# A change to a kernel

A Trainium2 kernel in Tile. Each change is traced through the code before it is run; then its result is given, and at the end why.

## The inputs

From the reference program:

~~~python
kernel_name = 'mk_xattn_ffn_d2_seqx_r4_85f874'
~~~

The reference program's inputs, by name, type and shape:

~~~text
x: float32 [8, 100, 512]
ctx_512: float32 [8, 361, 128]
L0_xattn_Wq: float32 [512, 512]
L0_xattn_Wkv_expand: float32 [1024, 128]
L0_xattn_Wout: float32 [512, 512]
L0_ffn_Wg: float32 [8, 512]
L0_ffn_W1: float32 [8, 352, 512]
L0_ffn_W2: float32 [8, 352, 512]
L0_ffn_W3: float32 [8, 512, 352]
L1_xattn_Wq: float32 [2048, 512]
L1_xattn_w_kc_q: float32 [16, 128, 384]
L1_xattn_w_kc_kv: float32 [16, 128, 128]
L1_xattn_W_qr: float32 [16, 384, 64]
L1_xattn_W_kr: float32 [16, 128, 64]
L1_xattn_Wo: float32 [512, 2048]
L1_ffn_w_gate_up: float32 [2816, 512]
L1_ffn_w_down: float32 [512, 1408]
~~~

## The kernel

This version passes the check below. Parts that the changes do not touch are left out, as marked.

~~~python
import math
from contextlib import ExitStack
import numpy as np
import concourse.bass as bass
import concourse.tile as tile
from concourse import mybir
from concourse.bass import ds, ts
from concourse.masks import make_identity
from concourse._compat import with_exitstack
F32 = mybir.dt.float32
BF16 = mybir.dt.bfloat16
I32 = mybir.dt.int32
AF = mybir.ActivationFunctionType
ALU = mybir.AluOpType
AX = mybir.AxisListType
P = 128
B, S, D = 8, 100, 512
N = B * S
L, DC = 361, 128
KC = D // P
NT = (N + P - 1) // P
ROWS = [min(P, N - t * P) for t in range(NT)]
HALF = N // 2
NH0, HD0 = 16, 32
NE, HE = 8, 352
# ... lines 26 to 32 left out
NH1, R1, CQ = 16, 64, 384
LC, LP = 3, 121
NI = 1408
OT, IT = 2 * NI // P, NI // P
LN_EPS = 1e-5
QMAX, QEPS = 127.0, 1e-8
RND = 1.5 * 2.0**23
NEG = -1e30
@with_exitstack
def tile_kernel(
    ctx: ExitStack,
    tc: tile.TileContext,
    x, ctx_n, ctx_t, rope_cos, rope_sin,
    wq0, wkv0, wout0, wg, w12, w3,
    wq1, wkcq, wqr, wkr, wkckv, wo1, wgu, wdn,
    out,
):
    nc = tc.nc
    def open_pool(name, bufs=1, side="left"):
# ... lines 52 to 64 stand in the diff
        if turn[0] % 2:
            nc.vector.tensor_copy(dst, src)
        else:
            nc.scalar.copy(dst, src)
    ident = keep.tile([P, P], F32, tag="ident", name="ident")
    make_identity(nc, ident)
    ident_bf = keep.tile([P, P], BF16, tag="ident_bf", name="ident_bf")
    nc.vector.tensor_copy(ident_bf, ident)
    ln_eps = keep.tile([P, 1], F32, tag="ln_eps", name="ln_eps")
    nc.vector.memset(ln_eps, LN_EPS)
    SPARE = P
    x_rows = tc.dram_tile([N + P, W], F32, name="x_rows")
# ... lines 77 to 83 stand in the diff
        r = ROWS[t]
        stats = small.tile([P, 6], F32, tag="stats", name="stats")
        nc.vector.bn_stats(stats[:r], xs[t][:r])
        mv = small.tile([P, 2], F32, tag="mv", name="mv")
        nc.vector.bn_aggr(mv[:r], stats[:r])
        sd = small.tile([P, 1], F32, tag="sd", name="sd")
        nc.scalar.activation(sd[:r], mv[:r, 1:2], AF.Sqrt, bias=ln_eps[:r])
        return mv, sd
    def layernorm(t, xn=None, stats=None):
        r = ROWS[t]
        mv, sd = stats or norm_stats(t)
        rstd = small.tile([P, 1], F32, tag="rstd", name="rstd")
        nc.vector.reciprocal(rstd[:r], sd[:r])
        if xn is None:
            xn = rows.tile([P, D], F32, tag="xn", name="xn")
        nc.vector.tensor_scalar(
            xn[:r], xs[t][:r], mv[:r, 0:1], rstd[:r], ALU.subtract, ALU.mult
        )
        return xn
    def layernorm_transposed(xnT):
        for t, r in enumerate(ROWS):
            xn = layernorm(t)
            pt = bank().rearrange("p (c q) -> p c q", c=KC)
            for c in range(KC):
                nc.tensor.transpose(pt[:, c, :r], xn[:r, ts(c, P)], ident[:r, :r])
            evacuate(xnT[:, :, ds(t * P, r)], pt[:, :, :r])
    def scales(amax, scale):
        nc.vector.tensor_scalar(scale, amax, 1.0 / QMAX, QEPS, ALU.mult, ALU.max)
        r = amax.shape[0]
        inv = small.tile([P, 1], F32, tag="inv", name="inv")[:r]
        nc.vector.reciprocal(inv, scale)
        return inv
    def rounded(v, q, inv, tmp):
        nc.vector.tensor_scalar(tmp, v, inv, RND, ALU.mult, ALU.add)
        nc.vector.tensor_scalar(q, tmp, RND, None, ALU.subtract)
    def quantise(v, q, scale, tmp, r, n):
        amax = small.tile([P, 1], F32, tag="amax", name="amax")
        nc.vector.tensor_reduce(amax[:r], v, AX.X, ALU.max, apply_absolute_value=True)
        rounded(v, q, scales(amax[:r], scale), tmp)
    def turn_by_dma(dst, q):
        nc.sync.dma_start_transpose(dst, q)
# ... lines 125 to 127 left out
    at, close_at = open_pool("attn0")
# ... lines 129 to 137 left out
    ctx0 = ate.tile([P, B, S], F32, tag="ctx0", name="ctx0")
# ... lines 139 to 146 left out
    nc.sync.dma_start(ctx0[:, : B // 2], ctx_t[:, : B // 2, 0:S])
# ... lines 148 to 152 left out
    nc.sync.dma_start(ctx0[:, B // 2 :], ctx_t[:, B // 2 :, 0:S])
# ... lines 154 to 159 left out
    def fold_load(i, beside=False):
        if beside:
            wq_p = atw.tile([P, 2 * D], F32, tag="pT", name=f"wq_p{i}")
# ... lines 163 to 166 left out
        else:
            wq_p = fw.tile([P, 2, D], F32, tag="wq_p", name=f"wq_p{i}")
            kq_p = fw.tile([P, 2, CQ // P, P], F32, tag="kq_p", name=f"kq_p{i}")
            qr_p = fw.tile([P, 2, CQ // P, R1], F32, tag="qr_p", name=f"qr_p{i}")
# ... lines 171 to 176 left out
    mask = at.tile([S, 4, S], BF16, tag="mask", name="mask")
    nc.gpsimd.memset(mask, 0.0)
    nc.gpsimd.affine_select(
        out=mask, in_=mask, compare_op=ALU.is_ge, fill=NEG, base=0,
        pattern=[[0, 4], [-1, S]], channel_multiplier=1,
# ... lines 182 to 190 left out
    in_order = tc.manual_schedule(
        engines={mybir.EngineType.PE, mybir.EngineType.DVE, mybir.EngineType.Activation}
    )
    in_order.__enter__()
    def keys(h, o0=0, o1=KC):
        for o in range(o0, o1):
# ... lines 197 to 201 left out
            nc.scalar.copy(kT[:, o, ts(h, HALF)], pk[:, :HALF])
    def token_stats(mvs, t0, t1):
        for t in range(t0, t1):
            r = ROWS[t]
            stats = small.tile([P, 6], F32, tag="stats", name="stats")
            nc.vector.bn_stats(stats[:r], xs[t][:r])
            nc.vector.bn_aggr(mvs[:r, t, :], stats[:r])
    def token_scales(mvs, sds, rstds, t0, t1):
        nc.scalar.activation(sds[:, t0:t1], mvs[:, t0:t1, 1], AF.Sqrt, bias=ln_eps)
        nc.vector.reciprocal(rstds[:, t0:t1], sds[:, t0:t1])
    def token_norm(t):
        r = ROWS[t]
        xn = ate.tile([P, D], F32, tag="xn0", name=f"xn0_{t}", bufs=NT)
        nc.vector.tensor_scalar(
            xn[:r], xs[t][:r], mv0[:r, t, 0:1], rstd0[:r, t : t + 1], ALU.subtract, ALU.mult
        )
        return xn
    def token_columns(t, xn):
        r = ROWS[t]
        pt = bank().rearrange("p (c q) -> p c q", c=KC)
        for c in range(KC):
            nc.tensor.transpose(pt[:, c, :r], xn[:r, ts(c, P)], ident[:r, :r])
        nc.scalar.copy(xnT[:, :, ds(t * P, r)], pt[:, :, :r])
    def queries0(b, n, parts=(0, 1)):
        per = 4 // n
        if parts[0] == 0:
            qT = atw.tile([P, KC, n * S], F32, tag=f"qT{n}", name=f"qT{b}")
            for i in range(n):
                queries_of[b + i] = qT[:, :, ts(i, S)]
                halves_of[b + i] = qT
        qT = halves_of[b]
        for o0 in [per * i for i in parts if per * i < KC]:
            pq = bank()
            for o in range(o0, o0 + per):
                for c in range(KC):
                    nc.tensor.matmul(
                        pq[:, ds((o - o0) * n * S, n * S)], wq_sb[:, c, ts(o, P)],
                        xnT[:, c, ds(b * S, n * S)], start=(c == 0), stop=(c == KC - 1),
                    )
            nc.scalar.activation(
                qT[:, ds(o0, per), :], pq[:, : KC * S].rearrange("p (c q) -> p c q", c=per),
                AF.Copy, scale=1.0 / math.sqrt(HD0),
            )
    def context_values(b):
        pv = bank()
        nc.tensor.matmul(pv[:S], ctx0[:, b, :], wkv_sb[:, D:], start=True, stop=True)
        v = atw.tile([S, D], F32, tag="v", name=f"v{b}", bufs=4)
        nc.scalar.copy(v, pv[:S])
        return v
    def attn0_scores(b, qT):
        sc = [bank() for _ in range(4)]
        for j in range(4):
            nc.tensor.matmul(
                sc[j][:S, : 4 * S], ident_bf[:S, :S], mask.rearrange("p g k -> p (g k)"),
                start=True, stop=False,
            )
        for g in range(4):
            for j in range(4):
                nc.tensor.matmul(
                    sc[j][:S, ts(g, S)],
                    qT[ds(32 * j, 32), g, :], kT[ds(32 * j, 32), g, ts(b, S)],
                    start=False, stop=(g == 3),
                )
        s = atw.tile([S, NH0, S], F32, tag="s", name=f"s{b}")
        mx = atw.tile([S, NH0], F32, tag="mx", name="mx")
        sm = atw.tile([S, NH0], F32, tag="sm", name="sm")
        return sc, s, mx, sm
    def less_max(sc, s, mx, j):
        rows4 = sc[j][:S, : 4 * S].rearrange("p (g k) -> p g k", g=4)
        nc.vector.tensor_reduce(mx[:, ts(j, 4)], rows4, AX.X, ALU.max)
        nc.vector.tensor_tensor(
            s[:, ts(j, 4), :], rows4,
            mx[:, ts(j, 4)].unsqueeze(2).to_broadcast([S, 4, S]), ALU.subtract,
        )
    def exponentials(s, half):
        nc.scalar.activation(s[:, ts(half, 8), :], s[:, ts(half, 8), :], AF.Exp)
    def shares(s, sm, half):
        part = s[:, ts(half, 8), :]
        nc.vector.tensor_reduce(sm[:, ts(half, 8)], part, AX.X, ALU.add)
        rs = atw.tile([S, 8], F32, tag="rs", name="rs")
        nc.vector.reciprocal(rs, sm[:, ts(half, 8)])
        nc.gpsimd.tensor_tensor(part, part, rs.unsqueeze(2).to_broadcast([S, 8, S]), ALU.mult)
    def weights_columns(s):
        pT = atw.tile([S, NH0, S], F32, tag="pT", name="pT")
        for j in range(4):
            pt = bank()
            for g in range(4):
                nc.tensor.transpose(pt[:S, ts(g, S)], s[:, 4 * j + g, :], ident[:S, :S])
            nc.scalar.copy(
                pT[:, ts(j, 4), :], pt[:S, : 4 * S].rearrange("p (g k) -> p g k", g=4)
            )
        return pT
    def attn0_values(b, v, pT):
        po = bank()
        for g in range(4):
            for j in range(4):
                nc.tensor.matmul(
                    po[ds(HD0 * j, HD0), ts(g, S)], v[:, ts(4 * g + j, HD0)],
                    pT[:, 4 * j + g, :], start=True, stop=True,
                )
        nc.scalar.copy(
            oT[:, :, ts(b, S)], po[:, : KC * S].rearrange("p (c q) -> p c q", c=KC)
        )
    QD = D // 4
    def project_part(t, po, lhs, rhs, chunks, c0, c1):
        r = ROWS[t]
        for c in range(c0, c1):
            if r == P:
                nc.tensor.matmul(
                    po[:, :D], lhs[:, c, ds(t * P, r)], rhs[:, c, :],
                    start=(c == 0), stop=(c == chunks - 1),
                )
                continue
            for j in range(4):
                nc.tensor.matmul(
                    po[ds(r * j, r), :QD], lhs[:, c, ds(t * P, r)], rhs[:, c, ts(j, QD)],
                    start=(c == 0), stop=(c == chunks - 1),
                )
    def project_add(t, po):
# ... lines 321 to 324 left out
        for j in range(4):
            cols = xs[t][:r, ts(j, QD)]
            nc.vector.tensor_tensor(cols, po[ds(r * j, r), :QD], cols, ALU.add)
    def project_tile(t, lhs, rhs, chunks):
        po = bank()
# ... lines 330 to 347 left out
    def first_half(b, between=lambda: None):
        _, s, mx, sm = soft[b]
# ... lines 350 to 354 left out
    def second_half(b, between=lambda: None):
        _, s, _, sm = soft[b]
# ... lines 357 to 363 left out
    for _ in range(3):
# ... lines 365 to 382 left out
    pT = columns_of_weights(0)
    second_half(1)
    finish_batch(0, pT)
    for b in range(2, 6):
# ... lines 387 to 389 left out
        pT = columns_of_weights(b - 1)
# ... lines 391 to 425 left out
    def gate_tile(tag, dtype=F32):
        return gp.tile([P, NT, NE], dtype, tag=tag, name=tag)
    def gate_col(tag, dtype=F32):
# ... lines 429 to 432 left out
    before = gp.tile([P, P], BF16, tag="before", name="before")
# ... lines 434 to 465 left out
    cand, rest, nb = (gate_tile(n) for n in ("cand", "rest", "nb"))
    hot, tmp = (gp.tile([P, 2, NT, NE], F32, tag=n, name=n) for n in ("hot", "tmp"))
    slot, upper, lower = (
        gp.tile([P, 2, NT], F32, tag=n, name=n) for n in ("slot", "upper", "lower")
    )
# ... lines 471 to 483 left out
    def gate_columns(t0, t1):
        if t0 == 0:
            gate_in.append(at.tile([P, KC, N], F32, tag="kT", name="gT"))
        xT = gate_in[0][:, :, ds(t0 * P, sum(ROWS[t0:t1]))]
        for t in range(t0, t1):
# ... lines 489 to 492 left out
            dst = xT[:, :, ds((t - t0) * P, r)]
# ... lines 494 to 498 left out
    def gate_scores(t0, t1, xT, between=lambda: None):
        n = sum(ROWS[t0:t1])
        parts = at.tile([P, n], F32, tag=f"parts{t0}", name=f"parts{t0}")
        for n0 in range(0, n, 512):
# ... lines 503 to 509 left out
            copy = nc.vector.tensor_copy if t0 else nc.scalar.copy
# ... lines 511 to 547 left out
        for r, c0, c1 in ((P, t0, full), (ROWS[-1], full, t1)):
# ... lines 549 to 558 left out
    def give_slots(t0, t1):
        g = slice(t0, t1)
        pr = bank()
        cols = slice(t0 * NE, t1 * NE)
# ... lines 563 to 655 left out
        pt = bank()
# ... lines 657 to 660 left out
    po = bank()
    project_part(2, po, oT, wout_sb, KC, 0, 2)
    pT = columns_of_weights(5)
# ... lines 664 to 669 left out
    po = bank()
    project_part(3, po, oT, wout_sb, KC, 0, 2)
    pT = columns_of_weights(6)
# ... lines 673 to 683 left out
    pT = columns_of_weights(7)
# ... lines 685 to 694 left out
    po = bank()
# ... lines 696 to 700 left out
    turned.append(at.tile([P, sum(ROWS[:5])], F32, tag="parts0", name="turned2")[:, : 2 * P])
# ... lines 702 to 739 left out
    for n, some in enumerate((first_group, both[:, 5, :], both[:, 6, :])):
# ... lines 741 to 751 left out
    def gather(e, tiles):
        got = []
# ... lines 754 to 767 left out
        for i, (_, n) in enumerate(SLOTS)
    ]
    slots = {0: gather(0, first_rows)}
# ... lines 771 to 784 left out
    sw = qw.tile([P, OT + KC], F32, tag="sw", name="sw")
    xT_first = qw.tile([P, KC, 2 * P], F32, tag="wkr", name="xT_first")
    def load_gate_up(n, pool=None):
        w = rows.tile([P, D], F32, tag="xn", name=f"gu{n}") if pool else qin.tile(
            [P, D], F32, tag="gu", name=f"gu{n}", bufs=GB
        )
        nc.sync.dma_start(w, wgu[ts(n, P), :])
        return n, w
# ... lines 793 to 796 left out
    def quantise_gate_up(n, w, pool=None):
        q = (pool or qin).tile([P, D], BF16, tag="gu_q", name=f"gu_q{n}", bufs=2 if pool else GB)
        quantise(w, q, sw[:, n : n + 1], w, P, D)
        return n, q
    def turn_gate_up(n, q):
        turn_by_dma(w1q[:, :, ts(n, P)], q)
# ... lines 803 to 832 left out
    spills = nc.values_load(
        spilt[0:1, 0:1], min_val=0, max_val=1,
        engines=[
# ... lines 836 to 839 left out
    with tc.If(spills > 0, preferred_fallthrough_block=True):
# ... lines 841 to 873 left out
        with tc.For_i(0, NE, 1, hint_engines=()):
# ... lines 875 to 886 left out
            with tc.For_i(0, NT, 1, hint_engines=()):
# ... lines 888 to 897 left out
                for m, (m0, mr) in enumerate(HCH):
                    pw = bank()
                    ups = [(0, UP[m], mr)] if m < 2 else [(0, UP64, 64), (64, HE, 32)]
                    for j, cols in enumerate(([(0, m0, mr)], ups)):
                        for to, at_col, n in cols:
                            for c in range(KC):
                                nc.tensor.matmul(
                                    pw[ds(to, n), ds(j * P, P)], w12_e[:, c, ds(at_col, n)],
# ... lines 906 to 909 left out
                    nc.vector.tensor_tensor(hT[:mr, m, :], s[:mr], pw[:mr, ds(P, P)], ALU.mult)
                py = bank()
                for m, (m0, mr) in enumerate(HCH):
# ... lines 913 to 916 left out
                nc.vector.tensor_scalar(y_t, py[:, :D], g_t, None, ALU.mult)
                nc.gpsimd.indirect_dma_start(
                    out=x_acc, out_offset=bass.IndirectOffsetOnAxis(ap=at_x, axis=0),
                    in_=y_t, in_offset=None, compute_op=ALU.add,
                )
                nc.vector.tensor_scalar(at_x, at_x, P, None, ALU.add)
                nc.vector.tensor_scalar(at_g, at_g, P, None, ALU.add)
# ... lines 924 to 929 left out
    def choices(e, got):
        gates = []
        for i, (xg, _) in enumerate(got):
            n = SLOTS[i][1]
            one = ffw.tile([P, 1], F32, tag="one", name=f"one{e}_{i}", bufs=4)[:n]
            nc.vector.tensor_scalar(one, xg[:, D + 2 : D + 3], float(NE - e), None, ALU.is_equal)
            gate = ffw.tile([P, 1], F32, tag="gate", name=f"gate{e}_{i}", bufs=4)[:n]
            nc.vector.scalar_tensor_tensor(
                gate, xg[:, D : D + 1], one, xg[:, D + 1 : D + 2], ALU.mult, ALU.add
            )
            place = small.tile([P, 1], I32, tag="place", name=f"place{e}_{i}")[:n]
            nc.vector.tensor_copy(place, xg[:, D + 3 :])
            gates.append((gate, place))
        return gates
    def columns_of(e, got):
        xgT = ffw.tile([P, KC, CAP], F32, tag="xgT", name=f"xgT{e}")
        for i, (s0, n) in enumerate(SLOTS):
            pt = bank().rearrange("p (c q) -> p c q", c=KC)
            for c in range(KC):
                nc.tensor.transpose(pt[:, c, :n], got[i][0][:, ts(c, P)], ident[:n, :n])
            if i % 2:
                nc.vector.tensor_copy(xgT[:, :, ds(s0, n)], pt[:, :, :n])
            else:
                nc.scalar.copy(xgT[:, :, ds(s0, n)], pt[:, :, :n])
# ... lines 954 to 956 left out
    def load_wo(*heads):
        for i in heads:
            if i > 4:
                wo_w = fw.tile([P, 2, D], F32, tag="wq_p", name=f"wo{i}")
                kv_w = fw.tile([P, 2, CQ // P, R1], F32, tag="qr_p", name=f"wk{i}")
                kv_w = kv_w.rearrange("p j c r -> p j (c r)")[:, :, :DC]
            else:
                n = 2 * (D + DC)
# ... lines 965 to 978 left out
    slots[1] = gather(1, second_rows)
    behind_slots = tc.issue_after(slots[1][-1][1])
    behind_slots.__enter__()
    gate_up_in = [load_gate_up(gate_up_left.pop(0)) for _ in range(GB)]
    down_in = load_down(0)
    in_order = tc.manual_schedule(
        engines={mybir.EngineType.PE, mybir.EngineType.DVE, mybir.EngineType.Activation}
    )
    in_order.__enter__()
# ... lines 988 to 992 left out
    for e in range(NE):
        w12_e, w3_e = experts.pop(e)
        xgT = turned
        hT = ffw.tile([P, 3, CAP], F32, tag="hT", name=f"hT{e}")
        def products(po, cols, c0=0, c1=KC):
            for c in range(c0, c1):
                nc.tensor.matmul(
                    po, w12_e[:, c, cols], xgT[:, c, :], start=(c == c0), stop=(c == c1 - 1)
                )
        def gate_and_up(m):
# ... lines 1003 to 1005 left out
            if m < 2:
# ... lines 1007 to 1009 left out
                nc.vector.tensor_tensor(hT[:, m, :], s, pw[:, ds(CAP, CAP)], ALU.mult)
                return
            products(pw[:, :CAP], ds(m0, P))
            for half in range(2):
                products(
                    pw[ds(64 * half, 64), ds(CAP, CAP)], ds(UP64, 64), 2 * half, 2 * half + 2
                )
            nc.scalar.activation(s[:mr], pw[:mr, :CAP], AF.Silu)
            nc.vector.tensor_tensor(hT[64:mr, m, :], s[64:mr], pw[mr:, :CAP], ALU.mult)
            up = ffw.tile([64, CAP], F32, tag="up", name="up", bufs=1)
            nc.vector.tensor_copy(up, pw[:64, ds(CAP, CAP)])
            nc.vector.tensor_tensor(up, up, pw[64:, ds(CAP, CAP)], ALU.add)
            nc.vector.tensor_tensor(hT[:64, m, :], s[:64], up, ALU.mult)
        slots.pop(e)
# ... lines 1024 to 1041 left out
        if e == KC + 1:
            behind_expert = tc.issue_after(last_in[0].ins)
            behind_expert.__enter__()
            load_wo(5, 6, 7)
            behind_expert.__exit__(None, None, None)
        if e + 1 < NE:
            gates_next = choices(e + 1, slots[e + 1])
        py = [bank() for _ in range(HC)]
# ... lines 1050 to 1061 left out
        for i in range(HC):
            gate, place = gates[i]
            n = SLOTS[i][1]
            y = rows.tile([P, D], F32, tag="xn", name=f"y{e}_{i}")[:n]
            if i % 2:
                nc.vector.tensor_scalar(y, py[i][:n], gate, None, ALU.mult)
            else:
                nc.scalar.activation(y, py[i][:n], AF.Copy, scale=gate)
            d = nc.gpsimd.indirect_dma_start(
                out=x_acc, out_offset=bass.IndirectOffsetOnAxis(ap=place[:, 0:1], axis=0),
                in_=y, in_offset=None, compute_op=ALU.add,
            )
            tc.declare_no_dep(
                d.ins, group=f"expert{e}", reason="a token has one slot at most of an expert"
            )
            tc.add_to_no_dep_group(f"expert{e}", d.ins)
        gates = gates_next
    behind_slots.__exit__(None, None, None)
# ... lines 1080 to 1083 left out
    for t, r in enumerate(ROWS):
        rows_in = nc.sync.dma_start(xs[t][:r], x_acc[ds(t * P, r), :])
    vo, close_vo = open_pool("wvo")
    wvo = vo.tile([P, NH1, D], F32, tag="wvo", name="wvo")
    def value_weights(i, heads=range(2)):
        wo_w, kv_w = wo_in[i]
        for j in heads:
            pw = bank()
            nc.tensor.matmul(pw[:, :D], kv_w[:, j, :], wo_w[:, j, :], start=True, stop=True)
            if j or i > 4:
                nc.scalar.copy(wvo[:, 2 * i + j, :], pw[:, :D])
            else:
                nc.vector.tensor_copy(wvo[:, 2 * i + j, :], pw[:, :D])
    def columns_of_norm(t, xn):
        r = ROWS[t]
        pt = bank().rearrange("p (c q) -> p c q", c=KC)
        for c in range(KC):
            nc.tensor.transpose(pt[:, c, :r], xn[:r, ts(c, P)], ident[:r, :r])
# ... lines 1102 to 1106 left out
    for t in range(2):
        first_stats.append(norm_stats(t))
# ... lines 1109 to 1111 left out
    for t, copy in enumerate((nc.vector.tensor_copy, nc.scalar.copy)):
        copy(xT_first[:, :, ts(t, P)], columns_of_norm(t, normed.pop(0)))
# ... lines 1114 to 1117 left out
    kvp, close_kvp = open_pool("context", bufs=2)
    ctxT = a1.tile([P, NH1, N], F32, tag="ctxT", name="ctxT")
    qr = ctxT[:, NH1 // 2 :, :]
    rot, close_rot = open_pool("rotation", bufs=3, side="right")
    xp, close_xp = open_pool("attn1_x", bufs=2, side="right")
    cos_sb = rot.tile([LP, LC, DC], F32, tag="cos", name="cos_sb", bufs=1)
    sin_sb = rot.tile([LP, LC, DC], F32, tag="sin", name="sin_sb", bufs=1)
    behind_rows = tc.issue_after(rows_in.ins)
    behind_rows.__enter__()
    nc.sync.dma_start(cos_sb, rope_cos)
    nc.sync.dma_start(sin_sb, rope_sin)
    behind_rows.__exit__(None, None, None)
    def context_in(b):
        kv = rot.tile([LP, LC, DC], F32, tag="kv", name=f"kv{b}")
        for c in range(LC):
            nc.sync.dma_start(kv[:, c, :], ctx_n[b, ds(c * (LP - 1), LP), :])
        return kv
    contexts = [context_in(b) for b in range(3)]
    for b in range(B):
        kv = contexts.pop(0)
        kvr = rot.tile([LP, LC, DC], F32, tag="turned", name=f"turned{b}", bufs=2)
        low, high = slice(0, DC // 2), slice(DC // 2, DC)
        nc.gpsimd.tensor_tensor(kvr, kv, cos_sb, ALU.mult)
# ... lines 1141 to 1163 stand in the diff
    def token_norms(tiles):
        if not normed:
            for t in tiles:
                xn = xp.tile([P, D], F32, tag="xn", name=f"xn2_{t}", bufs=3)
                normed.append(layernorm(t, xn))
    def token_rows(tiles):
        xT = xp.tile([P, KC, sum(ROWS[t] for t in tiles)], F32, tag="xT", name=f"xT2_{tiles[0]}")
        for t in tiles:
            r = ROWS[t]
            pt = columns_of_norm(t, normed.pop(0))
            nc.scalar.copy(xT[:, :, ds((t - tiles[0]) * P, r)], pt[:, :, :r])
        return xT
    xT_next = xT_first
    for g, tiles in enumerate(GROUPS):
# ... lines 1178 to 1180 left out
        more = g + 1 < len(GROUPS)
        if more:
            token_norms(GROUPS[g + 1])
        else:
            nc.scalar.activation(most, ln_eps, AF.Exp)
        for p0 in range(0, NH1 // 2, per):
            pq = bank()[:, : per * n].rearrange("p (i q) -> p i q", i=per)
            for i in range(per):
                for c in range(KC):
                    nc.tensor.matmul(
                        pq[:, i, :], wqf[:, c, ts(p0 + i, P)], xT[:, c, :],
                        start=(c == 0), stop=(c == KC - 1),
                    )
            if p0 == 4 and more:
                xT_next = token_rows(GROUPS[g + 1])
            evacuate(qr[:, ds(p0, per), ds(tiles[0] * P, n)], pq)
    in_order.__exit__(None, None, None)
    behind_rows = tc.issue_after(rows_in.ins)
    behind_rows.__enter__()
# ... lines 1200 to 1343 stand in the diff
    f2w, close_f2w = open_pool("ffn1w", bufs=2)
    pt = bank()
    nc.tensor.transpose(pt[: OT + KC, :P], sw, ident)
    swT = f2.tile([OT + KC, P], F32, tag="swT", name="swT")
    nc.scalar.copy(swT, pt[: OT + KC, :P])
    nc.sync.dma_start(scale_row, swT)
    swb = f2.tile([P, (OT + KC) * P], F32, tag="swb", name="swb")
    nc.sync.dma_start(
        swb, scale_row.rearrange("n p -> (n p)").unsqueeze(0).to_broadcast([P, (OT + KC) * P])
    )
    swb4 = f2.tile([P, 2, 3 * P], F32, tag="swb4", name="swb4")
    for g in range(4):
        for j in range(2):
            first = j * NI + min(3 * P * g, NI - 3 * P)
# ... lines 1358 to 1362 left out
    def quantised_rows(t):
# ... lines 1364 to 1366 left out
        sx = small.tile([P, 1], F32, tag="sx", name="sx")
        quantise(xn[:r], q[:r], sx[:r], xn[:r], r, D)
        return sx, q
    def columns_of_rows(t, xq):
# ... lines 1371 to 1375 left out
        pt = bank(BF16).rearrange("p (c q) -> p c q", c=8)
        for c in range(KC):
            nc.tensor.transpose(pt[:, c, :r], xq[:r, ts(c, P)], ident_bf[:r, :r])
        nc.scalar.copy(xqT[:, :, :r], pt[:, :KC, :r])
        return xqT
    def hidden(t, sx, xqT, last=False, put_off=False):
# ... lines 1382 to 1386 left out
        def part_most(k):
            nc.vector.tensor_reduce(
                most_of[:r, k : k + 1], hid[:r, ds(512 * k, min(512, NI - 512 * k))], AX.X,
                ALU.max, apply_absolute_value=True,
            )
        for k, c0 in enumerate(range(0, NI, 512)):
            n = min(512, NI - c0)
            pg, pu = bank(), bank()
            for pw, off in ((pg, c0), (pu, NI + c0)):
# ... lines 1396 to 1401 left out
            nc.vector.scalar_tensor_tensor(
                g[:r, :n], pg[:r, :n], sx[:r], swb[:r, ds(c0, n)], ALU.mult, ALU.mult
# ... lines 1404 to 1406 left out
            nc.vector.scalar_tensor_tensor(
                u[:r, :n], pu[:r, :n], sx[:r], swb[:r, ds(NI + c0, n)], ALU.mult, ALU.mult
            )
            if last and k == 2:
                part_most(1)
                nc.vector.tensor_tensor(hid[:r, ds(c0, n)], g[:r, :n], u[:r, :n], ALU.mult)
            else:
                nc.gpsimd.tensor_tensor(hid[:r, ds(c0, n)], g[:r, :n], u[:r, :n], ALU.mult)
# ... lines 1415 to 1419 left out
        sh = small.tile([P, 1], F32, tag="sh", name="sh", bufs=8)
        amax = small.tile([P, 1], F32, tag="amax", name="amax")
        nc.vector.tensor_reduce(amax[:r], most_of[:r], AX.X, ALU.max)
        inv = scales(amax[:r], sh[:r])
        def to_integers():
            for cols in (slice(0, 8 * P), slice(8 * P, NI)) if last else (slice(0, NI),):
                rounded(hid[:r, cols], q[:r, cols], inv, hid[:r, cols])
# ... lines 1427 to 1432 left out
    def to_quarters(src, name):
        dst = f2w.tile([P, 1], F32, tag=name, name=name)
        for g in range(4):
            nc.vector.tensor_copy(dst[ds(R4 * g, R4)], src)
        return dst
    def hidden4(sx, xqT):
        sx4 = to_quarters(sx[:R4], "sx4")
        got = []
        for j in range(2):
# ... lines 1442 to 1450 left out
            nc.vector.scalar_tensor_tensor(
                v, pw[:, :GROUP], sx4, swb4[:, j, :], ALU.mult, ALU.mult
# ... lines 1453 to 1455 left out
            got.append(v)
        g, u = got
        nc.vector.tensor_tensor(g, g, u, ALU.mult)
        amax4 = f2w.tile([P, 1], F32, tag="amax4", name="amax4")
        nc.vector.tensor_reduce(amax4, g, AX.X, ALU.max, apply_absolute_value=True)
# ... lines 1461 to 1463 left out
        amax = small.tile([P, 1], F32, tag="amax", name="amax")
        nc.vector.tensor_reduce(amax[:R4], most_of, AX.X, ALU.max)
        sh = small.tile([P, 1], F32, tag="sh", name="sh", bufs=8)
        inv4 = to_quarters(scales(amax[:R4], sh[:R4]), "inv4")
# ... lines 1468 to 1470 left out
    def columns_of_hidden4(q):
        pt = bank(BF16).rearrange("p (c q) -> p c q", c=8)
# ... lines 1473 to 1475 left out
        nc.scalar.copy(hqT, pt[:, :3, :])
        return hqT
    def down4(t, hqT, sh):
        pd = bank()
        for i, (g, c) in enumerate(CHUNKS4):
# ... lines 1481 to 1486 left out
        for j in range(4):
            nc.vector.scalar_tensor_tensor(
                y[:R4, ts(j, QD)], pd[ds(R4 * j, R4), :QD], sh[:R4],
                swb[:R4, ds(OT * P + j * QD, QD)], ALU.mult, ALU.mult,
            )
        nc.vector.tensor_tensor(y[:R4], y[:R4], xs[t][:R4], ALU.add)
# ... lines 1493 to 1503 left out
    def down_part(pd, hqT, i0, i1, cols=slice(0, D)):
        for i in range(i0, i1):
            nc.tensor.matmul(
                pd[:, cols], hqT[:, i, :], w2q[:, i, cols], start=(i == 0), stop=(i == IT - 1)
            )
    def finish_rows(t, pd, sh, y=None, cols=slice(0, D)):
        if y is None:
            y = f2w.tile([P, D], F32, tag="y", name="y", bufs=4)
        scale = swb[:, OT * P :]
        nc.vector.scalar_tensor_tensor(
            y[:, cols], pd[:, cols], sh, scale[:, cols], ALU.mult, ALU.mult
        )
        nc.vector.tensor_tensor(y[:, cols], y[:, cols], xs[t][:, cols], ALU.add)
        nc.sync.dma_start(out[ts(t, P), cols], y[:, cols])
# ... lines 1518 to 1521 left out
        pd = bank()
        down_part(pd, hqT, 0, IT)
        finish_rows(t, pd, sh)
    rows_q, hidden_q, hidden_T = {}, {}, []
    idle = f2w.tile([P, 1], F32, tag="idle", name="idle", bufs=1)
    def finish(kept):
        while len(hidden_T) > kept:
            down(*hidden_T.pop(0))
    order = [NT - 1, *range(NT - 1)]
    for k, t in enumerate(order):
        lead = 11
        tail = k == NT - 1
        if k:
            last = order[k - 1]
# ... lines 1536 to 1542 stand in the diff
        if tail:
            in_order = tc.manual_schedule(
                engines={mybir.EngineType.PE, mybir.EngineType.DVE, mybir.EngineType.Activation}
            )
            in_order.__enter__()
        if k:
            hidden_q[last] = hidden(last, sx, xqT, put_off=tail)
        if tail:
            nc.scalar.activation(idle, ln_eps, AF.Sqrt)
        project_part(t, po, ctxT, wvo, NH1, lead, NH1)
        project_add(t, po)
        rows_q[t] = quantised_rows(t)
        if not tail:
            finish(3 if k < NT - 2 else 2)
    nc.scalar.activation(idle, ln_eps, AF.Silu)
    q, sh = hidden_q.pop(last)()
    hidden_T.append((last, columns_of_hidden(last, q), sh))
    waiting = [(*a, bank()) for a in hidden_T[:2]]
    down_part(waiting[0][3], waiting[0][1], 0, IT)
    down_part(waiting[1][3], waiting[1][1], 0, 8)
    sx, xq = rows_q.pop(t)
# ... lines 1564 to 1567 left out
    for a in hidden_T[2:]:
        waiting.append((*a, bank()))
        down_part(waiting[-1][3], waiting[-1][1], 0, IT)
    hqT = columns_of_hidden(t, q)
    for u, _, s, pd in waiting[1:]:
        finish_rows(u, pd, s)
    y = f2w.tile([P, D], F32, tag="y", name="y", bufs=4)
    for cols in (slice(0, D // 2), slice(D // 2, D)):
        pd = bank()
        down_part(pd, hqT, 0, IT, cols)
        finish_rows(t, pd, sh, y, cols)
    in_order.__exit__(None, None, None)
    close_f2w()
    close_f2()
# ... lines 1582 to 1587 stand in the diff
    freqs = np.arange(L, dtype=f)[:, None] * inv_freq[None, :]
    sin = np.repeat(np.sin(freqs), 2, axis=-1).astype(f)
    cos = np.repeat(np.cos(freqs), 2, axis=-1).astype(f)
    sin[:, : DC // 2] *= -1
    sin = np.roll(sin, DC // 2, axis=1)
    tables = []
    for a in (cos, sin):
        chunks = np.stack([a[c * (LP - 1) : c * (LP - 1) + LP] for c in range(LC)], axis=1)
        chunks[0, 1:] = 0
        tables.append(np.ascontiguousarray(chunks))
    return tables
def kernel(**inputs):
    import concourse.bacc as bacc
    from concourse.bass_utils import run_bass_kernel_spmd
    a = {k: np.asarray(v) for k, v in inputs.items()}
    cos, sin = _rope_tables()
    ordered = [
# ... lines 1605 to 1621 left out
        ("wkr", a["L1_xattn_W_kr"].reshape(NH1 // 2, 2, DC, R1).transpose(1, 3, 0, 2).reshape(P, NH1 // 2, DC)),
# ... lines 1623 to 1628 left out
    arrays, args = {}, []
    for name, v in ordered:
        v = np.ascontiguousarray(v)
        arrays[f"in_{name}"] = v
        args.append(
            nc.dram_tensor(f"in_{name}", v.shape, mybir.dt.from_np(v.dtype), kind="ExternalInput").ap()
        )
    out = nc.dram_tensor("out_y", (N, D), F32, kind="ExternalOutput").ap()
    with tile.TileContext(nc) as tc:
        tile_kernel(tc, *args, out)
    r = run_bass_kernel_spmd(nc, [arrays], core_ids=[0])
    return np.asarray(r.results[0]["out_y"]).reshape(B, S, D)
~~~

## The check

Each version is built for the chip and then run in the instruction-level simulator with its race detector on. The run must end, and the outputs must be finite and agree with the reference within bounds. A version can fail by a data race, a semaphore race, a deadlock, NaN or inf, wrong values, a read of memory that it has not written, or a refusal by the build. The simulator fills memory that was never written with NaN and refuses most reads of bytes that still belong to an earlier tile. Tile gives a tile its slot at its first write; tiles of one tag take their slots in the order in which the code first writes them, while other ready work may be reordered; a deadlock over slots is found when the kernel is built.

## Change 1, to the kernel above

~~~diff
--- before.py
+++ after.py
@@ -52,13 +52,22 @@
         guard = tc.tile_pool(name=name, bufs=bufs, side=side)
         pool = guard.__enter__()
         return pool, lambda: guard.__exit__(None, None, None)
-    psum = ctx.enter_context(tc.tile_pool(name="psum", bufs=8, space=bass.MemoryType.PSUM))
+    def open_banks(name, bufs):
+        guard = tc.tile_pool(
+            name=name, bufs=bufs, space=bass.MemoryType.PSUM, reuse_waits="tile"
+        )
+        pool = guard.__enter__()
+        return pool, lambda: guard.__exit__(None, None, None)
+    psum, close_psum = open_banks("psum", 8)
+    bank_pools, bank_turn = [psum], [0]
     keep = ctx.enter_context(tc.tile_pool(name="keep", bufs=1))
     small = ctx.enter_context(tc.tile_pool(name="small", bufs=4))
     rows = ctx.enter_context(tc.tile_pool(name="rows", bufs=2))
     def bank(dtype=F32):
         cols = 512 if dtype == F32 else 1024
-        return psum.tile([P, cols], dtype, tag="bank", name="bank")
+        bank_turn[0] += 1
+        pool = bank_pools[bank_turn[0] % len(bank_pools)]
+        return pool.tile([P, cols], dtype, tag="bank", name="bank")
     turn = [0]
     def evacuate(dst, src):
         turn[0] += 1
@@ -77,7 +86,7 @@
     x_acc = tc.dram_tile([NR + SPARE, D], F32, name="x_acc")
     x_all_rows = tc.dram_tile([NR, D], F32, name="x_all_rows")
     spilt_gates = tc.dram_tile([NE * NR, 1], F32, name="spilt_gates")
-    ctx_rot = tc.dram_tile([B, LP, LC, DC], F32, name="ctx_rot")
+    ctx_rot = tc.dram_tile([B, L, DC], F32, name="ctx_rot")
     scale_row = tc.dram_tile([OT + KC, P], F32, name="scale_row")
     xs = [keep.tile([P, D], F32, tag=f"x{t}", name=f"x{t}") for t in range(NT)]
     def norm_stats(t):
@@ -1141,23 +1150,47 @@
         nc.gpsimd.tensor_tensor(kv, kv, sin_sb, ALU.mult)
         for to, of in ((low, high), (high, low)):
             nc.gpsimd.tensor_tensor(kvr[:, :, to], kvr[:, :, to], kv[:, :, of], ALU.add)
-        nc.gpsimd.dma_start(ctx_rot[b], kvr)
+        nc.gpsimd.dma_start(ctx_rot[b, :LP], kvr[:, 0, :])
+        nc.gpsimd.dma_start(
+            ctx_rot[b, LP:].rearrange("(c p) d -> p c d", c=LC - 1), kvr[1:, 1:, :]
+        )
         if b + 3 < B:
             contexts.append(context_in(b + 3))
+    NB = (L + 31) // 32
+    NBH = NB // 2
+    LAST = L - 32 * (NB - 1)
+    LCH = [(0, LP), (LP, LP - 1), (2 * LP - 1, LP - 1)]
     context_load = [None]
     def context_rows(b):
         kvr = kvp.tile([LP, LC, DC], F32, tag="kvr", name=f"kvr{b}")
-        d = nc.sync.dma_start(kvr, ctx_rot[b])
-        context_load[0] = d.ins
+        nc.sync.dma_start(kvr[:, 0, :], ctx_rot[b, :LP])
+        nc.sync.dma_start(
+            kvr[: LP - 1, 1:, :], ctx_rot[b, LP:].rearrange("(c p) d -> p c d", c=LC - 1)
+        )
         return kvr
+    def context_blocks(b):
+        got = []
+        for h in range(2):
+            kv4 = kvp.tile([P, NBH, DC], F32, tag="kv4", name=f"kv4_{b}_{h}", bufs=3)
+            n = NBH - h
+            for g in range(4):
+                d = nc.sync.dma_start(
+                    kv4[ds(32 * g, 32), :n, :],
+                    ctx_rot[b, ds(32 * NBH * h, 32 * n)].rearrange("(j p) d -> p j d", p=32),
+                )
+                if h:
+                    d = nc.sync.dma_start(kv4[ds(32 * g, LAST), n, :], ctx_rot[b, L - LAST :])
+            context_load[0] = d.ins
+            got.append(kv4)
+        return got
     def context_columns(b, kvr):
         pt = bank()[:, : LC * LP].rearrange("p (c l) -> p c l", c=LC)
-        for c in range(LC):
-            nc.tensor.transpose(pt[:, c, :], kvr[:, c, :], ident[:LP, :LP])
+        for c, (_, n) in enumerate(LCH):
+            nc.tensor.transpose(pt[:, c, :n], kvr[:n, c, :], ident[:n, :n])
         kvT = kvp.tile([P, L], F32, tag="kvT", name=f"kvT{b}")
         nc.scalar.copy(kvT[:, :LP], pt[:, 0, :])
         nc.vector.tensor_copy(
-            kvT[:, LP:].rearrange("p (c l) -> p c l", c=LC - 1), pt[:, 1:, 1:]
+            kvT[:, LP:].rearrange("p (c l) -> p c l", c=LC - 1), pt[:, 1:, : LP - 1]
         )
         return kvT
     GROUPS = [(0, 1), (2, 3), (4, 5, 6)]
@@ -1200,144 +1233,206 @@
     wkr_sb = qw.tile([P, NH1 // 2, DC], F32, tag="wkr", name="wkr_sb")
     nc.sync.dma_start(wkr_sb, wkr)
     behind_rows.__exit__(None, None, None)
-    kvr = context_rows(0)
-    kvT = context_columns(0, kvr)
+    kvrs, kvTs = {0: context_rows(0)}, {}
+    kv4s = {0: context_blocks(0)}
+    kvTs[0] = context_columns(0, kvrs[0])
     close_xp()
     close_rot()
     close_fold()
     a1w, close_a1w = open_pool("attn1w", bufs=2)
     late_loads = [load_gate_up(OT - LATER + i, a1w) for i in range(2)]
+    close_psum()
+    psum, close_psum = open_banks("psum_scores", 4)
+    bank_pools[:] = [psum]
+    four, close_four = open_banks("psum_four", 1)
     HP = NH1 // 2
-    BROWS = NH1 * S
-    BTILES = [(k, P) for k in range(0, BROWS - P + 1, P)]
-    TAIL = len(BTILES) * P
-    TR = BROWS - TAIL
-    VC = 4 * S
-    def pair_tile(b):
-        return a1w.tile([P, 2, 2, HP * S], F32, tag="qe", name=f"qe{b}")
-    def queries(b, qe, parts):
-        for part in parts:
-            pe = [bank(), bank()]
-            for i in range(2):
-                for par in range(2):
-                    nc.tensor.matmul(
-                        pe[par][:, ts(i, 2 * S)], wkr_sb[ds(R1 * par, R1), 2 * part + i, :],
-                        qr[ds(R1 * par, R1), 2 * part + i, ds(b * S, 2 * S)],
-                        start=True, stop=True,
-                    )
-            for par, copy in ((0, nc.vector.tensor_copy), (1, nc.scalar.copy)):
-                copy(
-                    qe[:, :, par, ds(2 * part * S, 2 * S)].rearrange("p b (i q) -> p i b q", i=2),
-                    pe[par][:, : 4 * S].rearrange("p (i b q) -> p i b q", i=2, b=2),
-                )
-    def of_batch(qe, k):
-        return qe[:, k].rearrange("p a q -> p (a q)")
-    of_scores = []
-    def scores(pieces, r, odd):
+    SB = 32 * (S // 32)
+    SR = S - SB
+    TR = NH1 * SR
+    HT = 2 * (SB // 32)
+    EP = 32 * NB
+    es = [a1w.tile([P, EP], F32, tag=f"e{i}", name=f"e{i}", bufs=1) for i in range(4)]
+    for e in es:
+        nc.gpsimd.memset(e[:, L:], 0.0)
+    pairs = {}
+    def four_banks():
+        return four.tile([P, 4, 512], F32, tag="four", name="four")
+    def queries(b, h, copies):
+        if b not in pairs:
+            qe = a1w.tile([P, 2 * NH1 * S], F32, tag="qe", name=f"qe{b}")
+            pairs[b] = (
+                qe[:, : 2 * NH1 * SB].rearrange("p (b a h s g q) -> p b a h s g q", b=2, a=2, h=2, g=4, q=32),
+                qe[:, 2 * NH1 * SB :].rearrange("p (b a i q) -> p b a i q", b=2, a=2, q=SR),
+            )
+        squares_of, rest_of = pairs[b]
+        pe = four_banks().rearrange("p (a k) (i q) -> p a (k i) q", a=2, i=2)
+        for g in range(4):
+            for par in range(2):
+                nc.tensor.matmul(
+                    pe[:, par, g, : 2 * S], wkr_sb[ds(R1 * par, R1), 4 * h + g, :],
+                    qr[ds(R1 * par, R1), 4 * h + g, ds(b * S, 2 * S)], start=True, stop=True,
+                )
+        for k in range(2):
+            for par in range(2):
+                copies[par](
+                    squares_of[:, k, par, h].rearrange("p s g q -> p g s q"),
+                    pe[:, par, :, ds(k * S, SB)].rearrange("p g (s q) -> p g s q", q=32),
+                )
+            copies[1](rest_of[:, k, :, ts(h, 4), :], pe[:, :, :, ds(k * S + SB, SR)])
+    def of_batch(b):
+        return [part[:, b % 2] for part in pairs[b - b % 2]]
+    work = []
+    for b in range(B):
+        work += [(b, h, a, s) for h in range(2) for a in range(2) for s in range(SB // 32)]
+        if b % 2 == 0:
+            work.append((b, None, None, None))
+    first_of = {b: work.index((b, 0, 0, 0)) for b in range(B)}
+    state, squares = {}, {}
+    def scores(n):
+        b, h, a, s = work[n]
         ps = bank()
-        for to, qe, kvT, k0, n in pieces:
+        if h is None:
+            for k in range(2):
+                nc.tensor.matmul(
+                    ps[ds(TR * k, TR), :L], of_batch(b + k)[1].rearrange("p a i q -> p (a i q)"),
+                    kvTs[b + k], start=True, stop=True,
+                )
+        else:
             nc.tensor.matmul(
-                ps[ds(to, n), :L], qe[:, ds(k0, n)], kvT, start=True, stop=True
+                ps[:, :L], of_batch(b)[0][:, a, h, s].rearrange("p g q -> p (g q)"), kvTs[b],
+                start=True, stop=True,
             )
         nm = small.tile([P, 1], F32, tag="nm", name="nm")
-        d = nc.vector.tensor_reduce(nm[:r], ps[:r, :L], AX.X, ALU.max, negate=True)
-        of_scores.append(d.ins)
-        e = a1w.tile([P, L], F32, tag="e", name="e", bufs=4)
+        nc.vector.tensor_reduce(nm, ps[:, :L], AX.X, ALU.max, negate=True)
+        e = es[n % 4]
         sm = small.tile([P, 1], F32, tag="sm1", name="sm1")
-        nc.scalar.activation(e[:r], ps[:r, :L], AF.Exp, bias=nm[:r], accum_out=sm[:r])
+        nc.scalar.activation(e[:, :L], ps[:, :L], AF.Exp, bias=nm, accum_out=sm)
+        state[n] = e, sm
+    def scaled(n):
+        e, sm = state[n]
         rs = small.tile([P, 1], F32, tag="rs1", name="rs1")
-        nc.vector.reciprocal(rs[:r], sm[:r])
-        (nc.vector if odd else nc.gpsimd).tensor_scalar_mul(e[:r], e[:r], rs[:r])
-        return e
-    def weights_transposed(e, into, r):
-        pt = bank()[:, : LC * P].rearrange("p (c q) -> p c q", c=LC)
-        for c in range(LC):
-            nc.tensor.transpose(pt[:LP, c, :r], e[:r, ds(c * (LP - 1), LP)], ident[:r, :r])
-        for dst, c0, n, frm in into:
-            evacuate(dst[:, :, ds(c0, n)], pt[:LP, :, ds(frm, n)])
-    def values(b, j, kvr, pT):
-        pT = pT[j // 2][:, :, ts(j % 2, VC)]
-        pc = bank()
-        for c in range(LC):
-            nc.tensor.matmul(
-                pc[:, :VC], kvr[:, c, :], pT[:, c, :], start=(c == 0), stop=(c == LC - 1)
-            )
-        evacuate(
-            ctxT.rearrange("p (i a) q -> p i a q", a=2)[:, ts(j % 2, 4), j // 2, ts(b, S)],
-            pc[:, :VC].rearrange("p (i q) -> p i q", i=4),
-        )
-    late, ready = [], []
-    def drain(n):
-        while len(late) > n:
-            late.pop(0)()
-    def halves_at(pT, k0, r):
-        into = []
-        for half in range(2):
-            c0, c1 = max(k0, half * 2 * VC), min(k0 + r, (half + 1) * 2 * VC)
-            if c0 < c1:
-                into.append((pT[half], c0 - half * 2 * VC, c1 - c0, c0 - k0))
-        return into
-    def behind(e, into, r, done, between=lambda: None):
-        weights_transposed(e, into, r)
-        between()
-        while ready:
-            values(*ready.pop(0))
-        ready.extend(done)
-    def weights_half(b, half):
-        return a1w.tile([LP, LC, 2 * VC], F32, tag="pT", name=f"pT{b}_{half}", bufs=3)
-    pair = pair_tile(0)
-    queries(0, pair, range(2))
-    qe = of_batch(pair, 0)
-    second_next = None
+        nc.vector.reciprocal(rs, sm)
+        if n < 4 or n % 4 == 3:
+            nc.scalar.activation(e[:, :L], e[:, :L], AF.Copy, scale=rs)
+        else:
+            nc.gpsimd.tensor_scalar_mul(e[:, :L], e[:, :L], rs)
+    def turned_squares(n):
+        e, _ = state.pop(n)
+        b, h, a, s = work[n]
+        if (b, h) not in squares:
+            squares[b, h] = a1w.tile([P, HT, EP], F32, tag="squares", name=f"sq{b}_{h}")
+        nc.vector.transpose(squares[b, h][:, a * (HT // 2) + s, :], e)
+    def values(b, h):
+        eT = squares.pop((b, h))
+        pc = four_banks()
+        cols = HT * 32
+        for j in range(NB):
+            n = 32 if j < NB - 1 else LAST
+            for g in range(4):
+                nc.tensor.matmul(
+                    pc[:, g, :cols].rearrange("p (t q) -> p t q", q=32),
+                    kv4s[b][j // NBH][ds(32 * g, n), j % NBH, :],
+                    eT[ds(32 * g, n), :, ts(j, 32)],
+                    start=(j == 0), stop=(j == NB - 1),
+                )
+        nc.scalar.copy(
+            ctxT[:, ds(HP * h, HP), ds(b * S, SB)].rearrange("p (i a) q -> p i a q", a=2),
+            pc[:, :, :cols].rearrange("p i (a q) -> p i a q", a=2),
+        )
+        if h:
+            kv4s.pop(b)
+    def rest_columns(n):
+        e, _ = state.pop(n)
+        pt = four_banks()[:, 0, : LC * P].rearrange("p (c q) -> p c q", c=LC)
+        for c, (c0, m) in enumerate(LCH):
+            nc.tensor.transpose(pt[:m, c, :], e[:, ds(c0, m)], ident)
+        eT = a1w.tile([LP, LC, P], F32, tag="rest", name=f"rest{n}", bufs=1)
+        nc.scalar.copy(eT[:, 0, :], pt[:LP, 0, :])
+        nc.scalar.copy(eT[: LP - 1, 1:, :], pt[: LP - 1, 1:, :])
+        state[n] = eT
+    def rest_values(n):
+        b = work[n][0]
+        eT = state.pop(n)
+        pc = four_banks()
+        for k in range(2):
+            for c, (_, m) in enumerate(LCH):
+                nc.tensor.matmul(
+                    pc[:, 0, ts(k, TR)], kvrs[b + k][:m, c, :], eT[:m, c, ts(k, TR)],
+                    start=(c == 0), stop=(c == LC - 1),
+                )
+        for k in range(2):
+            nc.scalar.copy(
+                ctxT[:, :, ds((b + k) * S + SB, SR)].rearrange("p (i a) q -> p a i q", a=2),
+                pc[:, 0, ts(k, TR)].rearrange("p (a i q) -> p a i q", a=2, q=SR),
+            )
+    def quantise_steps(n, w):
+        q = a1w.tile([P, D], BF16, tag="gu_q", name=f"gu_q{n}", bufs=2)
+        amax = small.tile([P, 1], F32, tag="amax", name="amax")
+        nc.vector.tensor_reduce(amax, w, AX.X, ALU.max, apply_absolute_value=True)
+        yield
+        inv = scales(amax, sw[:, n : n + 1])
+        nc.vector.tensor_scalar(w, w, inv, RND, ALU.mult, ALU.add)
+        yield
+        nc.vector.tensor_scalar(q, w, RND, None, ALU.subtract)
+        turn_gate_up(n, q)
+        if n + 2 < OT:
+            with tc.issue_after(context_load[0]):
+                late_loads.append(load_gate_up(n + 2, a1w))
+    copies = nc.vector.tensor_copy, nc.scalar.copy
+    on_scalar = nc.scalar.copy, nc.scalar.copy
+    AHEAD, LATE = 7, 3
+    due = {}
+    def at_step(n, f, *args):
+        due.setdefault(n, []).append(lambda: f(*args))
+    def next_columns(b):
+        kvTs[b] = context_columns(b, kvrs[b])
+    def next_context(b):
+        kvrs[b] = context_rows(b)
+        kv4s[b] = context_blocks(b)
+    at_step(HT, queries, 0, 1, copies)
     for b in range(B):
-        more = b + 1 < B
-        second = weights_half(b, 1) if b % 2 == 0 else second_next
-        pT = [weights_half(b, 0), second]
-        if more:
-            kvr_next = context_rows(b + 1)
-        for i in range(len(BTILES) + 1 - b % 2):
-            if i < len(BTILES):
-                k0, r = BTILES[i]
-                pieces, into = [(0, qe, kvT, k0, r)], halves_at(pT, k0, r)
-                ends = [
-                    j for j in range(NH1 // 4)
-                    if k0 < (j + 1) * VC <= k0 + r or (b % 2 and j == 3 and k0 + r == TAIL)
-                ]
-            else:
-                second_next = weights_half(b + 1, 1)
-                r, c0, ends = 2 * TR, TAIL - 2 * VC, [3]
-                pieces = [
-                    (TR * k, of_batch(pair, k), (kvT, kvT_next)[k], TAIL, TR) for k in range(2)
-                ]
-                into = [(pT[1], c0, TR, 0), (second_next, c0, TR, TR)]
-            e = scores(pieces, r, i % 2 if b or i else 1)
-            if not b and i == 2:
-                queries(0, pair, range(2, HP // 2))
-            done = [(b, j, kvr, pT) for j in ends]
-            late.append(lambda *between, a=(e, into, r, done): behind(*a, *between))
-            drain(3)
-            if more and b % 2 and i in (6, 9):
-                if i == 6:
-                    pair_next = pair_tile(b + 1)
-                queries(b + 1, pair_next, range(2) if i == 6 else range(2, HP // 2))
-            if b and i in (3, 9) and late_loads:
-                n, w = late_loads.pop(0)
-                with tc.issue_after(of_scores[8]):
-                    turn_gate_up(*quantise_gate_up(n, w, a1w))
-                if n + 2 < OT:
-                    with tc.issue_after(context_load[0]):
-                        late_loads.append(load_gate_up(n + 2, a1w))
-            if more and i == 10:
-                kvT_next = context_columns(b + 1, kvr_next)
-        if more:
-            if b % 2:
-                pair = pair_next
-            qe, kvr, kvT = of_batch(pair, (b + 1) % 2), kvr_next, kvT_next
-    drain(2)
-    po_first = bank()
-    late.pop(0)(lambda: project_part(0, po_first, ctxT, wvo, NH1, 0, 1))
-    late.pop(0)(lambda: project_part(0, po_first, ctxT, wvo, NH1, 1, 2))
-    values(*ready.pop(0))
+        n0 = first_of[b]
+        for h in range(2):
+            at_step(n0 + HT * (h + 1) - 1 + AHEAD, values, b, h)
+        if b + 1 < B:
+            at_step(n0 + 1, next_context, b + 1)
+            at_step(n0 + (1 if b % 2 else 9), next_columns, b + 1)
+        if b % 2 == 0:
+            n = n0 + 2 * HT
+            at_step(n + 4, rest_columns, n)
+            at_step(n + 8, rest_values, n)
+        elif b + 1 < B:
+            at_step(n0 + 8, queries, b + 1, 0, on_scalar)
+            at_step(n0 + 10, queries, b + 1, 1, on_scalar)
+    quantising = []
+    in_order = tc.manual_schedule(
+        engines={mybir.EngineType.PE, mybir.EngineType.DVE, mybir.EngineType.Activation}
+    )
+    in_order.__enter__()
+    queries(0, 0, copies)
+    po_first = None
+    for n in range(len(work) + AHEAD):
+        if n == len(work) + AHEAD - 1:
+            po_first = bank()
+            project_part(0, po_first, ctxT, wvo, NH1, 0, 4)
+        for f in due.pop(n, ()):
+            f()
+        if n < len(work):
+            scores(n)
+        if 0 <= n - 1 < len(work):
+            scaled(n - 1)
+        if 0 <= n - LATE < len(work) and work[n - LATE][1] is not None:
+            turned_squares(n - LATE)
+        if n >= 12 and n % 10 == 2 and late_loads:
+            quantising.append(quantise_steps(*late_loads.pop(0)))
+        if quantising and next(quantising[0], True):
+            quantising.pop(0)
+    assert not due and not quantising and not late_loads and not state
+    project_part(0, po_first, ctxT, wvo, NH1, 4, 6)
+    in_order.__exit__(None, None, None)
+    close_four()
+    psum, close_last = open_banks("psum_last", 4)
+    bank_pools.append(psum)
     close_a1w()
     close_kvp()
     f2, close_f2 = open_pool("ffn1")
@@ -1536,7 +1631,7 @@
             sx, xq = rows_q.pop(last)
             xqT = columns_of_rows(last, xq)
         po = po_first if t == 0 else bank()
-        project_part(t, po, ctxT, wvo, NH1, 0 if t else 2, lead)
+        project_part(t, po, ctxT, wvo, NH1, 0 if t else 6, lead)
         if k >= 2:
             q, sh = hidden_q.pop(order[k - 2])
             hidden_T.append((order[k - 2], columns_of_hidden(order[k - 2], q), sh))
@@ -1582,6 +1677,8 @@
     close_a1()
     close_vo()
     close_qw()
+    close_last()
+    close_psum()
 def _rope_tables():
     f = np.float32
     inv_freq = (f(1.0) / f(10000.0) ** (np.arange(0, DC, 2, dtype=f) / f(DC))).astype(f)
~~~

### Trace

1. Hunks in order.
- PSUM pools: `open_banks`, `bank_pools`, `bank_turn`; `bank()` takes its pool in rotation.
- DRAM `ctx_rot` becomes `[B, L, DC]`, written by two DMAs per batch.
- `context_rows` (tag `kvr`), new `context_blocks` (tag `kv4`, bufs=3) and `context_columns` (tag `kvT`, `LCH`).
- The attention-1 loop is rebuilt: `psum_scores` (4 banks), `psum_four` (one 4-bank tile), `es`, `squares`, `rest`, a step schedule `due`, and manual order on PE, DVE and Activation.
- `po_first` now carries chunks 0 to 5 of `wvo`, and later code starts at 6. Closes of `close_last` and `close_psum` are added.

2. Constants. S=100 gives SB=96, SR=4, TR=16·4=64, HT=6. L=361 gives NB=392//32=12, NBH=6, LAST=361-352=9, EP=384. Each batch has 2·2·3=12 square items, and even batches add one rest item. `first_of` is 0, 13, 25, 38, and so on. `len(work)` is 96+4=100, and the loop runs n=0..106.

3. `ctx_rot`. Chunk c of `kv` starts at row 120c. Chunk 0 gives rows 0..120. `kvr[1:, 1:, :]` gives rows 121..240 and 241..360, which is `LP:` split as 2 × 120. The reload puts 121 rows in chunk 0 and 120 in each of the others, and `LCH` reads exactly 121, 120, 120. Row 120 of chunks 1 and 2 is never loaded; is it read? `kvr[:n, c, :]` and `kvrs[b + k][:m, c, :]` stop at 120, so no.

4. `context_blocks`. For h=0, n=6 blocks cover rows 0..191. For h=1, n=5 blocks cover rows 192..351, and block 5 gets `LAST`=9 rows from 352. `values` at j=11 reads only 9 rows of each group. This closes.

5. PSUM banks. 4 + 4 = 8 banks. In `queries`, the view "p a (k i) q" puts parity 0 in banks 0 and 1 and parity 1 in banks 2 and 3, so the two row tiles never share a bank. In `values`, row tile 32g writes bank g, and each bank has its own start at j=0. The rest scores use column halves 0..63 and 64..127, in different quadrants, with start and stop together. These close.

6. `nc.vector.transpose` over [128, 384] turns 32×32 blocks in place. Block (g, j) of `squares` then holds keys on partitions 32g.. and queries on columns 32j.., as `eT[ds(32 * g, n), :, ts(j, 32)]` expects. The Trainium skill states that the VectorE transpose covers 32×32 blocks only, which is what is wanted here. Columns 361..383 of `e` were zeroed by the `memset`, so the transpose reads nothing unwritten.

7. Reuse of `es`. `scores(n)` writes `es[n % 4]`. Item n-4 was turned at step n-1. Rest item n is read by `rest_columns` at step n+4, where the `due` functions run before `scores(n+4)`. The order is right.

8. SBUF growth. `a1w` loses 28800 (`pT`) and 5888 (`e`, padded), and gains 18432 (`squares`), 6144 (`es`) and 1536 (`rest`), a net -8576. `kvp` gains 3·3072=9216. The net is +640 B while `a1w` is open. The full total depends on pools left out, so it cannot be formed. `LATER` is also left out: the trigger `n % 10 == 2` from 12 to 102 fires ten times, so the assertion holds for up to ten late loads.

9. Slots of `kvr`. `kvp` is opened with bufs=2 and the `kvr` tile gives no bufs of its own, so there are two slots. `kvr0` is loaded before the loop. `next_context(1)` at step 0+1=1 writes `kvr1` into the second slot. `next_columns(1)` at step 9 reads it. For b=1, n0=13: `at_step(n0 + 1, next_context, b + 1)` writes `kvr2` at step 14, which must take `kvr0`'s slot.

10. When is `kvr0` finished? Its readers are `context_columns(0, ...)` and the rest item. The rest item of pair 0 is n=0+2·6=12, and `at_step(n + 8, rest_values, n)` puts `rest_values(12)` at step 20. That function reads `kvrs[b + k][:m, c, :]` with b=0, k=0, which is `kvr0`. So `kvr0` is released only after PE work of step 20, and the DMA into `kvr2` waits for it.

11. Does anything on PE before step 20 need `kvr2`? For odd b, `n0 + (1 if b % 2 else 9)` is n0+1, so `next_columns(2)` is also at step 14, right after `next_context(2)`. It calls `context_columns(2, kvrs[2])`, whose `nc.tensor.transpose(pt[:, c, :n], kvr[:n, c, :], ...)` reads `kvr2` on PE. PE is under `manual_schedule`, so its code order stands: the step-14 transposes precede the step-20 matmuls.

12. The cycle: PE at step 14 waits for the `kvr2` load. That load waits for `kvr0`'s slot. The slot waits for `rest_values(12)`, which stands behind step 14 on PE. Could another order save it? The load may move on the sync queue, but the slot has only one way to become free. `kvr1` does not help, as the same `rest_values(12)` reads it with k=1. The cycle is closed on every schedule.

13. A second tight spot is `kv4` with three slots. `kv4_0_0`, `kv4_0_1` and `kv4_1_0` fill them, and `kv4_1_1`, asked for at step 1, waits for `values(0, 1)` at step 0+12-1+7=18. If the sync queue keeps code order, `kvr2` also stands behind that wait, while PE stops at step 14. This is a second cycle if the order holds; the first does not depend on it.

14. Other pairs. At b=3, n0=38, the load of `kvr4` is at step 39 and `rest_values(37)` is at step 45, so the same cycle would recur. `kvT` is sound: `kvT2` takes the slot of `kvT0`, last read by `scores(12)` at step 12.

15. Weighing. The layouts, banks and transposes agree with their readers. The unseen space total and `LATER` leave a small chance of a refusal first. The certain fault is the `kvr` slot cycle at step 14, which the scheduler meets while building. The forecast is a deadlock.

Verdict before the run: it deadlocks (chance of passing: 3 in 100).

### Result

The version deadlocked.

~~~text
DeadlockException: Deadlock detected!
Tile kv4_1_1_3323 (needed by I-3324, InstDMACopy from kernel.py::1177) is waiting for a slot of tag 'kv4' of pool 'context' (bufs=3); all of that tag's slots are held by kv4_0_0_3245, kv4_0_1_3250, kv4_1_0_3318.
Tile kvr2_3542 (needed by I-3543, InstDMACopy from kernel.py::1166) is waiting for a slot of tag 'kvr' of pool 'context' (bufs=2); all of that tag's slots are held by kvr0_3242, kvr1_3315.
If the tiles on a line above must be live at the same time, raise bufs= for their tag or give some of them another tag.
  line 1734, in kernel: with tile.TileContext(nc) as tc:
~~~

## Trying a fix

Steps 9 to 12 found it: `kvr2` waits while `kvr0` and `kvr1` hold the tag's two slots until `rest_values` at step 20. Of step 13, `kv4_1_1` merely waits for step 18. The odd-batch `next_columns` must follow step 20, yet precede `scores(25)`.

~~~diff
--- before.py
+++ after.py
@@ -1397,5 +1397,5 @@
         if b + 1 < B:
             at_step(n0 + 1, next_context, b + 1)
-            at_step(n0 + (1 if b % 2 else 9), next_columns, b + 1)
+            at_step(n0 + 9, next_columns, b + 1)
         if b % 2 == 0:
             n = n0 + 2 * HT
~~~

`next_columns` for batches 2, 4 and 6 moves to steps 22, 47 and 72, behind `rest_values` at 20, 45 and 70 and before scores at 25, 50 and 75. `kv4_1_1` gets its slot after step 18 and is first read at 25; later batches repeat that margin. No slot is added, so space stays unchanged. The risk left is a hidden fault in the rebuilt layouts or in the bank rotation afterwards. Chance of passing: 77 in 100.

The patched version passed the check.

The run confirms that placing the odd-batch `next_columns` at `n0 + 9` cures the fault for the check; the patched version was not run on a chip. It gives up only lead: batch 2's columns come three steps before `scores(25)`, not eleven. "later batches repeat that margin" is loose: the slot for `kv4_2_1` comes free at step 31 and the tile is first read at 37, six steps against seven. No other place needs mending.

## Why change 1 failed

The deciding rule follows from Tile's slot rule and the manual order: a slot is freed only after its tile's last reader, and where no other slot of the tag can come free, an engine held to code order must not need the new tile before that reader if the reader stands behind it on the same engine. Before the change, `context_columns` ran at `i == 10` of a batch, after the previous batch's delayed items had drained.

On a chip nothing would be seen: the build ends before there is a program.

On a chip. The build stops while the instructions are being ordered, so no program exists and nothing reaches a chip.

The trace in hindsight. Steps 9 to 12 decided it and hold. Step 13's second cycle depends on the sync queue keeping code order, and no run tested it alone; the `kv4` wait by itself closes no cycle, since its slot comes free at step 18 and the tile is first read at 25. The patched version leaves the `kv4` lines alone and passes. Step 8 left the space total and `LATER` open; the patched version changes neither a size nor the `late_loads` trigger, so its pass settles both.

To carry over. When a hand-ordered software pipeline prefetches into a tag with few slots, write down for each new tile the step of its first in-order reader and the step of the last reader of the tile it replaces, delayed pair items included; where both stand on one ordered engine, the second must come first.
